# Re-spread of the prologue: chunk-level transposes interleaved with matmuls, VectorE sharing normalization, first bias and residual loads moved to the SyncE queue, and reordered VectorE tile work

A Trainium2 kernel in raw Bass for eight cores, reviewed for correctness before it was run.

## The reference

~~~python
import numpy as np
import jax
import jax.numpy as jnp
def _softmax(x, axis=-1):
    return jax.nn.softmax(x, axis=axis)
def _gelu(x):
    return jax.nn.gelu(x, approximate=True)
def _silu(x):
    return jax.nn.silu(x)
def _sigmoid(x):
    return jax.nn.sigmoid(x)
def _layernorm(x, axis=-1, eps=1e-5):
    m = jnp.mean(x, axis=axis, keepdims=True)
    v = jnp.var(x, axis=axis, keepdims=True)
    return (x - m) / jnp.sqrt(v + eps)
def _scatter_add(tgt, idx, src, axis=0):
    return tgt.at[idx].add(src)
def _segment_sum(src, seg, n):
    return jax.ops.segment_sum(src, seg, n)
kernel_name = 'mk_seq_preln_d1_jaxref_4096_51372c'
def setup_inputs(seed: int = 0):
    np.random.seed(seed)
    _w = jnp.asarray
    def _L0_attn_setup():
        import jax, jax.numpy as jnp
        import numpy as np
        B, C, L = (64, 512, 4096)
        key = jax.random.key(seed)
        x = jax.random.normal(key, (B, C, L), dtype=jnp.float32)
        return {'x': x}
    _L0_attn_in = _L0_attn_setup()
    def _L0_ffn_setup():
        import jax, jax.numpy as jnp
        import numpy as np
        B, S, DIN, DOUT = (4, 2048, 4096, 4096)
        key = jax.random.key(seed)
        k1, k2, k3 = jax.random.split(key, 3)
        x = jax.random.normal(k1, (B, S, DIN), dtype=jnp.float32)
        bound_w = 1.0 / np.sqrt(DIN)
        weight = jax.random.uniform(k2, (DOUT, DIN), minval=-bound_w, maxval=bound_w, dtype=jnp.float32)
        bias = jax.random.uniform(k3, (DOUT,), minval=-bound_w, maxval=bound_w, dtype=jnp.float32)
        kk = jnp.asarray(1.0, dtype=jnp.float32)
        aa = jnp.asarray(1.0, dtype=jnp.float32)
        return {'x': x, 'weight': weight, 'bias': bias, 'kk': kk, 'aa': aa}
    _L0_ffn_in = _L0_ffn_setup()
    _d = {
        "L0_attn_x": _L0_attn_in["x"],
        "L0_ffn_weight": _L0_ffn_in["weight"],
        "L0_ffn_bias": _L0_ffn_in["bias"],
        "L0_ffn_kk": _L0_ffn_in["kk"],
        "L0_ffn_aa": _L0_ffn_in["aa"],
    }
    _x0 = _d["L0_attn_x"]
    _d["L0_attn_x"] = jax.random.normal(jax.random.fold_in(jax.random.key(seed), 1), (1, 8192, 4096), dtype=_x0.dtype)
    del _x0
    return _d
def reference(L0_attn_x, L0_ffn_weight, L0_ffn_bias, L0_ffn_kk, L0_ffn_aa):
    def _L0_attn_ref(x):
        import jax, jax.numpy as jnp
        import numpy as np
        B, C, L = (64, 512, 4096)
        b, c, l = x.shape
        q = jnp.transpose(x, (2, 0, 1))
        scale = jnp.asarray(c, x.dtype) ** 0.5
        scores = jnp.einsum('lnc,lmc->lnm', q, q) / scale
        prob = jax.nn.softmax(scores, axis=-1)
        msg = jnp.einsum('lnm,lmc->lnc', prob, q)
        return x + jnp.transpose(msg, (1, 2, 0))
    def _L0_ffn_ref(x, weight, bias, kk, aa):
        import jax, jax.numpy as jnp
        import numpy as np
        B, S, DIN, DOUT = (4, 2048, 4096, 4096)
        w_b = aa * jnp.tanh(kk * weight)
        y = jnp.einsum('bsi,oi->bso', x, w_b)
        return y + bias
    x = L0_attn_x
    x = x + _L0_attn_ref(_layernorm(x, axis=-1))
    x = x + _L0_ffn_ref(_layernorm(x, axis=-1), L0_ffn_weight, L0_ffn_bias, L0_ffn_kk, L0_ffn_aa)
    return x
~~~

## The kernel before

This version passed the check below.

~~~python
import contextlib
import numpy as np
import ml_dtypes
import concourse.bass as bass
import concourse.mybir as mybir
from concourse.bass_utils import run_bass_kernel_spmd
F32 = mybir.dt.float32
BF16 = mybir.dt.bfloat16
I32 = mybir.dt.int32
AF = mybir.ActivationFunctionType
ALU = mybir.AluOpType
EPS = 1e-5
NCORES = 8
D = 4096
TOK = 1024
NT = TOK // 128
NO = D // 512
PPB = 16
PW = 1024
NCH = 4
CW = D // NCH
RING = 4
NBANK = 6
NRB = 4
RS_MAGIC = float(0x5F1FFFF9)
RS_A = 2.38924456
RS_C = 0.703952253
RS_B = 3.0 / (RS_C * RS_C)
RS_K = 0.5 * RS_C * RS_C * RS_C
_NC_CACHE = {}
ARRIVAL = [("x", 0), ("w", 1), ("x", 1), ("w", 3), ("x", 2), ("w", 3), ("x", 3), ("w", 3),
           ("x", 4), ("w", 3), ("x", 5), ("w", 8), ("x", 6), ("w", 6), ("x", 7)]
JOIN = [1, 4, 7, 10, 13, 16]
EARLY = 5
JOIN6 = 4
JOIN7 = 9
POOL_TILES = 6
def tensor_order():
    todo = []
    joined = []
    for p in range(PPB + 1):
        for t, j in enumerate(JOIN):
            if j == p:
                todo.append(("T", t))
                todo += [("U", t, 0, q) for q in range(p)]
                joined.append(t)
        if p < PPB:
            todo += [("U", t, 0, p) for t in joined]
    for p in range(PPB):
        for t, j in ((6, JOIN6), (7, JOIN7)):
            if j == p:
                todo.append(("T", t))
                todo += [("U", t, 0, q) for q in range(PPB)]
        todo += [("U", t, 1, p) for t in range(EARLY)]
    for ot in range(1, NO):
        for t in range(EARLY if ot == 1 else 0, NT):
            todo += [("U", t, ot, p) for p in range(PPB)]
    return todo
def build_nc():
    nc = bass.Bass("TRN2", target_bir_lowering=False)
    x_h = nc.dram_tensor("x", [TOK, D], F32, kind="ExternalInput")
    w_h = nc.dram_tensor("wpieces", [NO * PPB * 128, PW], F32, kind="ExternalInput")
    br_h = nc.dram_tensor("biasrow", [1, D], F32, kind="ExternalInput")
    kk_h = nc.dram_tensor("kk", [128, 1], F32, kind="ExternalInput")
    aa_h = nc.dram_tensor("aa", [128, 1], F32, kind="ExternalInput")
    id_h = nc.dram_tensor("ident", [128, 128], BF16, kind="ExternalInput")
    y_h = nc.dram_tensor("y", [TOK, D], F32, kind="ExternalOutput")
    es = contextlib.ExitStack()
    def sb(name, shape, dt):
        return es.enter_context(nc.sbuf_tensor(name, shape, dt))
    h2T = sb("h2T", [128, NT * D], BF16)
    wp = [sb(f"wp{i}", [128, PPB * PW], BF16) for i in range(2)]
    xs = [sb(f"xs{i}", [128, D], F32) for i in range(2)]
    h2b = sb("h2b", [128, D], BF16)
    wr = [sb(f"wr{i}", [128, PW], F32) for i in range(RING)]
    rb = [sb(f"rb{i}", [128, 512], F32) for i in range(NRB)]
    outs = [sb(f"outs{i}", [128, 512], F32) for i in range(NRB)]
    bb = [sb(f"bb{i}", [128, 512], F32) for i in range(2)]
    kk = sb("kk_sb", [128, 1], F32)
    aa = sb("aa_sb", [128, 1], F32)
    aak = sb("aak", [128, 1], F32)
    ident = sb("ident_sb", [128, 128], BF16)
    stats = sb("stats", [128, 48], F32)
    mv = [sb(f"mv{i}", [128, 2], F32) for i in range(2)]
    sc = sb("sc", [128, 8], F32)
    late = [h2T[:, (4 + 2 * i) * D:(6 + 2 * i) * D].bitcast(F32) for i in range(2)]
    x_of = [xs[0], xs[1], late[0], late[1], xs[0], xs[1], xs[0], xs[1]]
    before = {4: 0, 5: 1, 6: 4, 7: 5}
    cf = [sb(f"cf{i}", [128, 2], F32) for i in range(2)]
    s1a = sb("s1a", [128, NT], F32)
    b1a = sb("b1a", [128, NT], F32)
    acc = [es.enter_context(nc.psum_tensor(f"acc{i}", [128, 512], F32)) for i in range(NBANK)]
    ptr = [es.enter_context(nc.psum_tensor(f"ptr{i}", [128, CW], BF16)) for i in range(2)]
    def sem(name):
        return es.enter_context(nc.semaphore(name))
    s_const = sem("s_const")
    s_x = [[sem(f"s_x{i}_{c}") for c in range(NCH)] for i in range(4)]
    s_w = [sem(f"s_w{i}") for i in range(RING)]
    s_rb = [sem(f"s_rb{i}") for i in range(NRB)]
    s_bb = [sem(f"s_bb{i}") for i in range(2)]
    s_y = [sem(f"s_y{i}") for i in range(NRB)]
    s_z = [sem(f"s_z{i}") for i in range(NRB)]
    s_cf = sem("s_cf")
    s_nA = sem("s_nA")
    s_nP = sem("s_nP")
    s_tr = sem("s_tr")
    s_eA = sem("s_eA")
    s_eD = sem("s_eD")
    s_wt = sem("s_wt")
    s_grp = sem("s_grp")
    s_ev = sem("s_ev")
    todo = tensor_order()
    closed, bank_of, bank_free = [], {}, {}
    free = [(i, 0) for i in range(NBANK)]
    for u in todo:
        if u[0] == "U" and u[3] == 0:
            bank_of[u[1], u[2]], bank_free[u[1], u[2]] = free.pop(0)
        if u[0] == "U" and u[3] == PPB - 1:
            closed.append((u[1], u[2]))
            free.append((bank_of[u[1], u[2]], len(closed)))
    nth = {g: i for i, g in enumerate(closed)}
    last_of = {ot: max(nth[g] for g in closed if g[1] == ot) for ot in range(NO)}
    NG = len(closed)
    def act_chunks(t):
        return (0, 1) if t < POOL_TILES else (0, 1, 2, 3)
    nA, nP = {}, {}
    for t in range(NT):
        for c in range(NCH):
            if c in act_chunks(t):
                nA[t, c] = len(nA) + 1
            else:
                nP[t, c] = len(nP) + 1
    def wait_normalized(eng, t, c):
        if (t, c) in nA:
            eng.wait_ge(s_nA, nA[t, c])
        else:
            eng.wait_ge(s_nP, nP[t, c])
    def wait_transposed(eng, t, c):
        eng.wait_ge(s_eA if c % 2 == 0 else s_eD, 2 * t + c // 2 + 1)
    block = es.enter_context(nc.Block())
    @block.sync
    def _(sync):
        sync.dma_start(ident[:, :], id_h[:, :]).then_inc(s_const, 16)
        sync.dma_start(kk[:, :], kk_h[:, :]).then_inc(s_const, 16)
        sync.dma_start(aa[:, :], aa_h[:, :]).then_inc(s_const, 16)
        def load_x(t):
            for c in range(NCH):
                if t in before:
                    wait_normalized(sync, before[t], c)
                sync.dma_start(x_of[t][:, c * CW:(c + 1) * CW],
                               x_h[t * 128:(t + 1) * 128, c * CW:(c + 1) * CW]).then_inc(s_x[t % 4][c], 16)
        def load_w(w):
            if w >= RING:
                sync.wait_ge(s_wt, w - RING + 1)
            sync.dma_start(wr[w % RING][:, :],
                           w_h[w * 128:(w + 1) * 128, :]).then_inc(s_w[w % RING], 16)
        w = 0
        for kind, n in ARRIVAL:
            if kind == "x":
                load_x(n)
            else:
                for _ in range(n):
                    load_w(w)
                    w += 1
        while w < NO * PPB:
            load_w(w)
            w += 1
        for i in range(NG - NT, NG):
            t, ot = closed[i]
            sync.wait_ge(s_ev, i + 1)
            sync.dma_start(y_h[t * 128:(t + 1) * 128, ot * 512:(ot + 1) * 512],
                           outs[i % NRB][:, :]).then_inc(s_z[i % NRB], 16)
        for i in range(NRB):
            sync.wait_ge(s_y[i], 16 * ((NG - NT) // NRB))
            sync.wait_ge(s_z[i], 16 * (NT // NRB))
    @block.gpsimd
    def _(gpsimd):
        def normalize(t):
            gpsimd.wait_ge(s_cf, t + 1)
            for c in (2, 3):
                if t > 0:
                    gpsimd.wait_ge(s_tr, 4 * (t - 1) + c + 1)
                gpsimd.tensor_scalar(h2b[:, c * CW:(c + 1) * CW], x_of[t][:, c * CW:(c + 1) * CW],
                                     cf[t % 2][:, 0:1], cf[t % 2][:, 1:2],
                                     ALU.mult, ALU.add).then_inc(s_nP, 1)
        def load_bias(ot):
            if ot >= 2:
                gpsimd.wait_ge(s_ev, last_of[ot - 2] + 1)
            gpsimd.dma_start(bb[ot % 2][:, :],
                             bass.AP(br_h, ot * 512, [[0, 128], [1, 512]])).then_inc(s_bb[ot % 2], 16)
        def load_res(i):
            t, ot = closed[i]
            if i >= NRB:
                gpsimd.wait_ge(s_ev, i - NRB + 1)
            gpsimd.dma_start(rb[i % NRB][:, :],
                             x_h[t * 128:(t + 1) * 128, ot * 512:(ot + 1) * 512]).then_inc(s_rb[i % NRB], 16)
        for t in range(POOL_TILES):
            normalize(t)
            if t == 3:
                load_bias(0)
                load_bias(1)
                for i in range(NRB):
                    load_res(i)
        for i in range(NG):
            t, ot = closed[i]
            gpsimd.wait_ge(s_ev, i + 1)
            if i < NG - NT:
                gpsimd.dma_start(y_h[t * 128:(t + 1) * 128, ot * 512:(ot + 1) * 512],
                                 outs[i % NRB][:, :]).then_inc(s_y[i % NRB], 16)
            if i + NRB < NG:
                load_res(i + NRB)
            for o in range(2, NO):
                if last_of[o - 2] == i:
                    load_bias(o)
    @block.vector
    def _(vector):
        def rsqrt(v, y, tmp):
            vector.tensor_scalar(y.bitcast(I32), v.bitcast(I32), -0.5, RS_MAGIC, ALU.mult, ALU.add)
            vector.drain()
            vector.tensor_scalar(tmp, y, y, v, ALU.mult, ALU.mult)
            vector.drain()
            vector.scalar_tensor_tensor(y, tmp, -RS_A, y, ALU.add, ALU.mult)
            vector.drain()
            vector.tensor_scalar(tmp, y, y, v, ALU.mult, ALU.mult)
            vector.drain()
            vector.scalar_tensor_tensor(y, tmp, -RS_B, y, ALU.add, ALU.mult)
            vector.drain()
        def statistics(t):
            for c in range(NCH):
                vector.wait_ge(s_x[t % 4][c], 16 * (t // 4 + 1))
                for j in range(2):
                    k = 2 * c + j
                    vector.bn_stats(stats[:, 6 * k:6 * k + 6], x_of[t][:, 512 * k:512 * (k + 1)])
            vector.drain()
            vector.bn_aggr(mv[t % 2][:, 0:2], stats[:, 0:48])
            vector.drain()
        def coefficients(t):
            p = t % 2
            mean, var = mv[p][:, 0:1], mv[p][:, 1:2]
            v, y, tmp, s6 = sc[:, 0:1], sc[:, 1:2], sc[:, 2:3], sc[:, 3:4]
            s1 = s1a[:, t:t + 1]
            vector.tensor_scalar(v, var, EPS, None, ALU.add)
            vector.drain()
            rsqrt(v, y, tmp)
            vector.tensor_scalar(s1, y, 2.0 * RS_K, 1.0, ALU.mult, ALU.add)
            vector.tensor_scalar(b1a[:, t:t + 1], y, mean, -2.0 * RS_K, ALU.mult, ALU.mult)
            vector.drain()
            vector.tensor_scalar(tmp, var, s1, s1, ALU.mult, ALU.mult)
            vector.drain()
            vector.tensor_scalar(v, tmp, EPS, None, ALU.add)
            vector.drain()
            rsqrt(v, y, tmp)
            if t >= 2:
                for c in range(NCH):
                    wait_normalized(vector, t - 2, c)
            vector.tensor_scalar(cf[p][:, 0:1], y, s1, aak[:, :], ALU.mult, ALU.mult)
            vector.drain()
            vector.tensor_scalar(cf[p][:, 1:2], cf[p][:, 0:1], mean, -1.0,
                                 ALU.mult, ALU.mult).then_inc(s_cf, 1)
        def evict_transposed(t):
            for c in (1, 3):
                vector.wait_ge(s_tr, 4 * t + c + 1)
                vector.tensor_copy(h2T[:, t * D + c * CW:t * D + (c + 1) * CW],
                                   ptr[1][:, :]).then_inc(s_eD, 1)
        def evict(i):
            t, ot = closed[i]
            r, o = rb[i % NRB], outs[i % NRB]
            vector.wait_ge(s_rb[i % NRB], 16 * (i // NRB + 1))
            vector.wait_ge(s_bb[ot % 2], 16 * (ot // 2 + 1))
            vector.scalar_tensor_tensor(r[:, :], r[:, :], s1a[:, t:t + 1], bb[ot % 2][:, :],
                                        ALU.mult, ALU.add)
            vector.drain()
            if i >= NG - NT + NRB:
                vector.wait_ge(s_z[i % NRB], 16 * ((i - NG + NT) // NRB))
            elif i >= NRB:
                vector.wait_ge(s_y[i % NRB], 16 * (i // NRB))
            vector.wait_ge(s_grp, i + 1)
            vector.scalar_tensor_tensor(o[:, :], acc[bank_of[t, ot]][:, :], b1a[:, t:t + 1], r[:, :],
                                        ALU.add, ALU.add).then_inc(s_ev, 1)
        vector.wait_ge(s_const, 48)
        vector.tensor_scalar(aak[:, :], aa[:, :], RS_K, None, ALU.mult)
        done = 0
        statistics(0)
        for t in range(NT):
            coefficients(t)
            if t + 1 < NT:
                statistics(t + 1)
            evict_transposed(t)
            upto = todo.index(("T", t))
            n = sum(1 for u in todo[:upto] if u[0] == "U" and u[3] == PPB - 1)
            while done < n:
                evict(done)
                done += 1
        while done < NG:
            evict(done)
            done += 1
    @block.scalar
    def _(scalar):
        def tanh_piece(w):
            ot, p = divmod(w, PPB)
            if p == 0 and ot >= 2:
                scalar.wait_ge(s_grp, last_of[ot - 2] + 1)
            scalar.wait_ge(s_w[w % RING], 16 * (w // RING + 1))
            scalar.activation(wp[ot % 2][:, p * PW:(p + 1) * PW], wr[w % RING][:, :],
                              AF.Tanh, bias=0.0, scale=kk[:, :]).then_inc(s_wt, 1)
        def normalize(t):
            scalar.wait_ge(s_cf, t + 1)
            for c in act_chunks(t):
                if t > 0:
                    scalar.wait_ge(s_tr, 4 * (t - 1) + c + 1)
                scalar.activation(h2b[:, c * CW:(c + 1) * CW], x_of[t][:, c * CW:(c + 1) * CW],
                                  AF.Identity, bias=cf[t % 2][:, 1:2],
                                  scale=cf[t % 2][:, 0:1]).then_inc(s_nA, 1)
        def evict_transposed(t):
            for c in (0, 2):
                scalar.wait_ge(s_tr, 4 * t + c + 1)
                scalar.copy(h2T[:, t * D + c * CW:t * D + (c + 1) * CW],
                            ptr[0][:, :]).then_inc(s_eA, 1)
        scalar.wait_ge(s_const, 48)
        w = 0
        tile = 0
        for kind, n in ARRIVAL:
            if kind == "w":
                for _ in range(n):
                    tanh_piece(w)
                    w += 1
                normalize(tile)
                evict_transposed(tile)
                tile += 1
        normalize(tile)
        evict_transposed(tile)
        while w < NO * PPB:
            tanh_piece(w)
            w += 1
    @block.tensor
    def _(tensor):
        tensor.wait_ge(s_const, 48)
        for _ in range(60):
            tensor.matmul(acc[0][:, 0:128], ident[:, :], ident[:, :], start=True, stop=True)
        seen_w = 0
        seen_t = set()
        for u in todo:
            if u[0] == "T":
                t = u[1]
                for c in range(NCH):
                    wait_normalized(tensor, t, c)
                    i = 4 * t + c
                    if i >= 2:
                        wait_transposed(tensor, (i - 2) // 4, (i - 2) % 4)
                    for q in range(8):
                        mm = tensor.transpose(ptr[i % 2][:, q * 128:(q + 1) * 128],
                                              h2b[:, c * CW + q * 128:c * CW + (q + 1) * 128], ident[:, :])
                    mm.then_inc(s_tr, 1)
                continue
            _, t, ot, p = u
            if ot * PPB + p >= seen_w:
                seen_w = ot * PPB + p + 1
                tensor.wait_ge(s_wt, seen_w)
            if (t, p // 4) not in seen_t:
                seen_t.add((t, p // 4))
                wait_transposed(tensor, t, p // 4)
            if p == 0 and bank_free[t, ot]:
                tensor.wait_ge(s_ev, bank_free[t, ot])
            for q in range(2):
                k = 2 * p + q
                mm = tensor.matmul(acc[bank_of[t, ot]][:, :],
                                   h2T[:, t * D + k * 128:t * D + (k + 1) * 128],
                                   wp[ot % 2][:, k * 512:(k + 1) * 512],
                                   start=(k == 0), stop=(k == 2 * PPB - 1))
            if p == PPB - 1:
                mm.then_inc(s_grp, 1)
    es.close()
    return nc
def kernel(L0_attn_x, L0_ffn_weight, L0_ffn_bias, L0_ffn_kk, L0_ffn_aa):
    x = np.asarray(L0_attn_x, np.float32).reshape(8192, D)
    W = np.asarray(L0_ffn_weight, np.float32)
    bias = np.asarray(L0_ffn_bias, np.float32)
    kk_v = np.float32(np.asarray(L0_ffn_kk))
    aa_v = np.float32(np.asarray(L0_ffn_aa))
    wpieces = np.ascontiguousarray(
        W.T.reshape(PPB, 2, 128, NO, 512).transpose(3, 0, 2, 1, 4).reshape(NO * PPB * 128, PW))
    biasrow = np.ascontiguousarray(bias.reshape(1, D))
    kk_b = np.full((128, 1), kk_v, np.float32)
    aa_b = np.full((128, 1), aa_v, np.float32)
    ident = np.eye(128, dtype=ml_dtypes.bfloat16)
    if "nc" not in _NC_CACHE:
        _NC_CACHE["nc"] = build_nc()
    nc = _NC_CACHE["nc"]
    in_maps = []
    for c in range(NCORES):
        in_maps.append({
            "x": x[c * TOK:(c + 1) * TOK, :],
            "wpieces": wpieces,
            "biasrow": biasrow,
            "kk": kk_b,
            "aa": aa_b,
            "ident": ident,
        })
    res = run_bass_kernel_spmd(nc, in_maps, core_ids=list(range(NCORES)))
    out = np.concatenate([np.asarray(r["y"]) for r in res.results], axis=0)
    return out.reshape(1, 8192, D).astype(np.float32, copy=False)
~~~

## The change

The change aims to start matmuls earlier and keep TensorE busy while token tiles arrive. Each tile's transposes are split into four chunks with accumulating matmuls between them, and tiles join the first output block sooner. VectorE takes a share of the normalization. The constants move to the ScalarE queue, and the first bias and residual loads move to the SyncE queue with their own semaphores. VectorE now finishes pending output groups before it handles the next tile.

~~~diff
--- before.py
+++ after.py
@@ -28,31 +28,39 @@
 RS_B = 3.0 / (RS_C * RS_C)
 RS_K = 0.5 * RS_C * RS_C * RS_C
 _NC_CACHE = {}
 ARRIVAL = [("x", 0), ("w", 1), ("x", 1), ("w", 3), ("x", 2), ("w", 3), ("x", 3), ("w", 3),
-           ("x", 4), ("w", 3), ("x", 5), ("w", 8), ("x", 6), ("w", 6), ("x", 7)]
-JOIN = [1, 4, 7, 10, 13, 16]
+           ("x", 4), ("w", 3), ("b", 2), ("r", 4), ("x", 5), ("w", 8), ("x", 6), ("w", 6), ("x", 7)]
+JOIN = [0, 3, 6, 9, 12]
 EARLY = 5
 JOIN6 = 4
 JOIN7 = 9
-POOL_TILES = 6
 def tensor_order():
     todo = []
     joined = []
-    for p in range(PPB + 1):
-        for t, j in enumerate(JOIN):
-            if j == p:
-                todo.append(("T", t))
-                todo += [("U", t, 0, q) for q in range(p)]
-                joined.append(t)
-        if p < PPB:
-            todo += [("U", t, 0, p) for t in joined]
+    def join(t, ready, filler):
+        todo.extend([("T", t, 0), ("T", t, 1)])
+        todo.extend(filler[:4])
+        todo.append(("T", t, 2))
+        todo.extend(filler[4:])
+        todo.extend(("U", t, 0, q) for q in ready if q < 4)
+        todo.append(("T", t, 3))
+        todo.extend(("U", t, 0, q) for q in ready if q >= 4)
     for p in range(PPB):
-        for t, j in ((6, JOIN6), (7, JOIN7)):
-            if j == p:
-                todo.append(("T", t))
-                todo += [("U", t, 0, q) for q in range(PPB)]
-        todo += [("U", t, 1, p) for t in range(EARLY)]
+        filler = [("U", t, 0, p) for t in joined]
+        if p in JOIN:
+            t = len(joined)
+            join(t, range(p + 1), filler)
+            joined.append(t)
+        else:
+            todo += filler
+    join(5, range(PPB), [])
+    for p in range(PPB):
+        filler = [("U", t, 1, p) for t in range(EARLY)]
+        if p in (JOIN6, JOIN7):
+            join(6 if p == JOIN6 else 7, range(PPB), filler)
+        else:
+            todo += filler
     for ot in range(1, NO):
         for t in range(EARLY if ot == 1 else 0, NT):
             todo += [("U", t, ot, p) for p in range(PPB)]
     return todo
@@ -93,8 +101,11 @@
     ptr = [es.enter_context(nc.psum_tensor(f"ptr{i}", [128, CW], BF16)) for i in range(2)]
     def sem(name):
         return es.enter_context(nc.semaphore(name))
     s_const = sem("s_const")
+    s_r0 = [sem(f"s_r0{i}") for i in range(NRB)]
+    s_b0 = [sem(f"s_b0{i}") for i in range(2)]
+    s_nD = sem("s_nD")
     s_x = [[sem(f"s_x{i}_{c}") for c in range(NCH)] for i in range(4)]
     s_w = [sem(f"s_w{i}") for i in range(RING)]
     s_rb = [sem(f"s_rb{i}") for i in range(NRB)]
     s_bb = [sem(f"s_bb{i}") for i in range(2)]
@@ -120,30 +131,22 @@
             free.append((bank_of[u[1], u[2]], len(closed)))
     nth = {g: i for i, g in enumerate(closed)}
     last_of = {ot: max(nth[g] for g in closed if g[1] == ot) for ot in range(NO)}
     NG = len(closed)
-    def act_chunks(t):
-        return (0, 1) if t < POOL_TILES else (0, 1, 2, 3)
-    nA, nP = {}, {}
+    norm_of, norm_count = {}, {}
     for t in range(NT):
-        for c in range(NCH):
-            if c in act_chunks(t):
-                nA[t, c] = len(nA) + 1
-            else:
-                nP[t, c] = len(nP) + 1
+        for c, e in enumerate("ADPP" if t < 6 else "ADAD"):
+            norm_of[t, c] = e, sum(1 for v in norm_of.values() if v[0] == e) + 1
     def wait_normalized(eng, t, c):
-        if (t, c) in nA:
-            eng.wait_ge(s_nA, nA[t, c])
-        else:
-            eng.wait_ge(s_nP, nP[t, c])
+        e, n = norm_of[t, c]
+        eng.wait_ge({"A": s_nA, "D": s_nD, "P": s_nP}[e], n)
+    def normalizes(t, e):
+        return [c for c in range(NCH) if norm_of[t, c][0] == e]
     def wait_transposed(eng, t, c):
         eng.wait_ge(s_eA if c % 2 == 0 else s_eD, 2 * t + c // 2 + 1)
     block = es.enter_context(nc.Block())
     @block.sync
     def _(sync):
-        sync.dma_start(ident[:, :], id_h[:, :]).then_inc(s_const, 16)
-        sync.dma_start(kk[:, :], kk_h[:, :]).then_inc(s_const, 16)
-        sync.dma_start(aa[:, :], aa_h[:, :]).then_inc(s_const, 16)
         def load_x(t):
             for c in range(NCH):
                 if t in before:
                     wait_normalized(sync, before[t], c)
@@ -157,8 +160,17 @@
         w = 0
         for kind, n in ARRIVAL:
             if kind == "x":
                 load_x(n)
+            elif kind == "b":
+                for o in range(n):
+                    sync.dma_start(bb[o][:, :],
+                                   bass.AP(br_h, o * 512, [[0, 128], [1, 512]])).then_inc(s_b0[o], 16)
+            elif kind == "r":
+                for i in range(n):
+                    t, ot = closed[i]
+                    sync.dma_start(rb[i][:, :], x_h[t * 128:(t + 1) * 128,
+                                                    ot * 512:(ot + 1) * 512]).then_inc(s_r0[i], 16)
             else:
                 for _ in range(n):
                     load_w(w)
                     w += 1
@@ -176,32 +188,25 @@
     @block.gpsimd
     def _(gpsimd):
         def normalize(t):
             gpsimd.wait_ge(s_cf, t + 1)
-            for c in (2, 3):
+            for c in normalizes(t, "P"):
                 if t > 0:
                     gpsimd.wait_ge(s_tr, 4 * (t - 1) + c + 1)
                 gpsimd.tensor_scalar(h2b[:, c * CW:(c + 1) * CW], x_of[t][:, c * CW:(c + 1) * CW],
                                      cf[t % 2][:, 0:1], cf[t % 2][:, 1:2],
                                      ALU.mult, ALU.add).then_inc(s_nP, 1)
         def load_bias(ot):
-            if ot >= 2:
-                gpsimd.wait_ge(s_ev, last_of[ot - 2] + 1)
+            gpsimd.wait_ge(s_ev, last_of[ot - 2] + 1)
             gpsimd.dma_start(bb[ot % 2][:, :],
                              bass.AP(br_h, ot * 512, [[0, 128], [1, 512]])).then_inc(s_bb[ot % 2], 16)
         def load_res(i):
             t, ot = closed[i]
-            if i >= NRB:
-                gpsimd.wait_ge(s_ev, i - NRB + 1)
+            gpsimd.wait_ge(s_ev, i - NRB + 1)
             gpsimd.dma_start(rb[i % NRB][:, :],
                              x_h[t * 128:(t + 1) * 128, ot * 512:(ot + 1) * 512]).then_inc(s_rb[i % NRB], 16)
-        for t in range(POOL_TILES):
+        for t in range(6):
             normalize(t)
-            if t == 3:
-                load_bias(0)
-                load_bias(1)
-                for i in range(NRB):
-                    load_res(i)
         for i in range(NG):
             t, ot = closed[i]
             gpsimd.wait_ge(s_ev, i + 1)
             if i < NG - NT:
@@ -242,10 +247,10 @@
             vector.tensor_scalar(v, var, EPS, None, ALU.add)
             vector.drain()
             rsqrt(v, y, tmp)
             vector.tensor_scalar(s1, y, 2.0 * RS_K, 1.0, ALU.mult, ALU.add)
+            vector.drain()
             vector.tensor_scalar(b1a[:, t:t + 1], y, mean, -2.0 * RS_K, ALU.mult, ALU.mult)
-            vector.drain()
             vector.tensor_scalar(tmp, var, s1, s1, ALU.mult, ALU.mult)
             vector.drain()
             vector.tensor_scalar(v, tmp, EPS, None, ALU.add)
             vector.drain()
@@ -256,18 +261,30 @@
             vector.tensor_scalar(cf[p][:, 0:1], y, s1, aak[:, :], ALU.mult, ALU.mult)
             vector.drain()
             vector.tensor_scalar(cf[p][:, 1:2], cf[p][:, 0:1], mean, -1.0,
                                  ALU.mult, ALU.mult).then_inc(s_cf, 1)
+            vector.drain()
+            for c in normalizes(t, "D"):
+                if t > 0:
+                    vector.wait_ge(s_tr, 4 * (t - 1) + c + 1)
+                vector.tensor_scalar(h2b[:, c * CW:(c + 1) * CW], x_of[t][:, c * CW:(c + 1) * CW],
+                                     cf[p][:, 0:1], cf[p][:, 1:2], ALU.mult, ALU.add).then_inc(s_nD, 1)
         def evict_transposed(t):
             for c in (1, 3):
                 vector.wait_ge(s_tr, 4 * t + c + 1)
                 vector.tensor_copy(h2T[:, t * D + c * CW:t * D + (c + 1) * CW],
                                    ptr[1][:, :]).then_inc(s_eD, 1)
         def evict(i):
             t, ot = closed[i]
             r, o = rb[i % NRB], outs[i % NRB]
-            vector.wait_ge(s_rb[i % NRB], 16 * (i // NRB + 1))
-            vector.wait_ge(s_bb[ot % 2], 16 * (ot // 2 + 1))
+            if i < NRB:
+                vector.wait_ge(s_r0[i], 16)
+            else:
+                vector.wait_ge(s_rb[i % NRB], 16 * (i // NRB))
+            if ot < 2:
+                vector.wait_ge(s_b0[ot], 16)
+            else:
+                vector.wait_ge(s_bb[ot % 2], 16 * (ot // 2))
             vector.scalar_tensor_tensor(r[:, :], r[:, :], s1a[:, t:t + 1], bb[ot % 2][:, :],
                                         ALU.mult, ALU.add)
             vector.drain()
             if i >= NG - NT + NRB:
@@ -279,19 +296,17 @@
                                         ALU.add, ALU.add).then_inc(s_ev, 1)
         vector.wait_ge(s_const, 48)
         vector.tensor_scalar(aak[:, :], aa[:, :], RS_K, None, ALU.mult)
         done = 0
-        statistics(0)
         for t in range(NT):
-            coefficients(t)
-            if t + 1 < NT:
-                statistics(t + 1)
-            evict_transposed(t)
-            upto = todo.index(("T", t))
+            upto = todo.index(("T", t, 0))
             n = sum(1 for u in todo[:upto] if u[0] == "U" and u[3] == PPB - 1)
             while done < n:
                 evict(done)
                 done += 1
+            statistics(t)
+            coefficients(t)
+            evict_transposed(t)
         while done < NG:
             evict(done)
             done += 1
     @block.scalar
@@ -304,9 +319,9 @@
             scalar.activation(wp[ot % 2][:, p * PW:(p + 1) * PW], wr[w % RING][:, :],
                               AF.Tanh, bias=0.0, scale=kk[:, :]).then_inc(s_wt, 1)
         def normalize(t):
             scalar.wait_ge(s_cf, t + 1)
-            for c in act_chunks(t):
+            for c in normalizes(t, "A"):
                 if t > 0:
                     scalar.wait_ge(s_tr, 4 * (t - 1) + c + 1)
                 scalar.activation(h2b[:, c * CW:(c + 1) * CW], x_of[t][:, c * CW:(c + 1) * CW],
                                   AF.Identity, bias=cf[t % 2][:, 1:2],
@@ -315,8 +330,11 @@
             for c in (0, 2):
                 scalar.wait_ge(s_tr, 4 * t + c + 1)
                 scalar.copy(h2T[:, t * D + c * CW:t * D + (c + 1) * CW],
                             ptr[0][:, :]).then_inc(s_eA, 1)
+        scalar.dma_start(ident[:, :], id_h[:, :]).then_inc(s_const, 16)
+        scalar.dma_start(kk[:, :], kk_h[:, :]).then_inc(s_const, 16)
+        scalar.dma_start(aa[:, :], aa_h[:, :]).then_inc(s_const, 16)
         scalar.wait_ge(s_const, 48)
         w = 0
         tile = 0
         for kind, n in ARRIVAL:
@@ -340,18 +358,17 @@
         seen_w = 0
         seen_t = set()
         for u in todo:
             if u[0] == "T":
-                t = u[1]
-                for c in range(NCH):
-                    wait_normalized(tensor, t, c)
-                    i = 4 * t + c
-                    if i >= 2:
-                        wait_transposed(tensor, (i - 2) // 4, (i - 2) % 4)
-                    for q in range(8):
-                        mm = tensor.transpose(ptr[i % 2][:, q * 128:(q + 1) * 128],
-                                              h2b[:, c * CW + q * 128:c * CW + (q + 1) * 128], ident[:, :])
-                    mm.then_inc(s_tr, 1)
+                _, t, c = u
+                wait_normalized(tensor, t, c)
+                i = 4 * t + c
+                if i >= 2:
+                    wait_transposed(tensor, (i - 2) // 4, (i - 2) % 4)
+                for q in range(8):
+                    mm = tensor.transpose(ptr[i % 2][:, q * 128:(q + 1) * 128],
+                                          h2b[:, c * CW + q * 128:c * CW + (q + 1) * 128], ident[:, :])
+                mm.then_inc(s_tr, 1)
                 continue
             _, t, ot, p = u
             if ot * PPB + p >= seen_w:
                 seen_w = ot * PPB + p + 1
~~~

## The check

The check is the build for the chip, then a run in the instruction-level simulator with its race detector on. The run must end, and the outputs must be finite and agree with the reference within bounds. The ways it can end:

A. it passes
B. a data race: two accesses to the same memory (SBUF, PSUM or DRAM) that nothing orders, a PSUM bank conflict among them
C. a semaphore race: a wait that different increments can meet, or an increment or clear that is not ordered with a wait and can change what the wait sees
D. deadlock or hang: instructions wait on each other for ever, whether the build finds the cycle, the simulator stops, or the run times out
E. NaN or inf turns up in an output or on the way
F. wrong values: finite, but they differ from the reference by more than the check allows
G. a read of memory that was never written or still holds another tile's data, or an access out of bounds
H. the build refuses the kernel: no space, an operand or instruction that the hardware rules do not allow, or a check of the builder such as low-precision accumulation
I. the chip stops the program with an error

## The review, before the run

**VectorE and GpSimd order around tile 5 (least trusted).** The VectorE loop now runs `evict(done)` for every group closed before `("T", t, 0)`, and only then `statistics(t)` and `coefficients(t)`. The old loop ran `coefficients(t)` first.

- With `JOIN = [0, 3, 6, 9, 12]`, tiles 0 to 4 are joined by p=12. At p=15 the five groups (0,0) to (4,0) close, and `join(5, ...)` comes after them.
- For t=1 to 4, n is 0. For t=5, n is 5, so VectorE runs `evict(0)` to `evict(4)` before `coefficients(5)`.
- `evict(0)` to `evict(3)` wait on `s_r0[i]` and `s_b0[0]`, which SyncE feeds. They can finish.
- `evict(4)` has i = NRB. It executes `vector.wait_ge(s_rb[i % NRB], 16 * (i // NRB))`, which is `s_rb[0] >= 16`.
- The only increment that can meet this is GpSimd's `load_res(4)`, issued at i=0 of its `for i in range(NG)` loop.
- That loop starts only after `for t in range(6): normalize(t)`. `normalize(5)` opens with `gpsimd.wait_ge(s_cf, t + 1)`, so it needs `s_cf >= 6`.
- `s_cf` rises once per `coefficients(t)`. Before `coefficients(5)` it stands at 5, and `coefficients(5)` sits behind `evict(4)` on VectorE.

VectorE therefore waits for GpSimd and GpSimd waits for VectorE. A second wait in `evict(4)` closes the same cycle: `s_y[0] >= 16` needs GpSimd's first output DMA, which is also behind `normalize(5)`.

The other engines follow. ScalarE stops in `normalize(5)` after tanh piece 20. TensorE stops at `T(5,0)`. SyncE stops at weight 25, which needs `s_wt >= 22` while only 21 pieces are done. Four residual buffers cannot cover five groups. The old order published `s_cf` = 6 before the first evict, so it did not have this cycle.

**Progress before that point.** Tile joins match ScalarE's sequence. `T(1,0)` follows U p=2, and ScalarE normalizes tile 1 after pieces 1 to 3. Tiles 2, 3 and 4 match in the same way at p=6, 9 and 12. Each `T(t,3)` needs earlier pieces, `s_eD` and the normalization of its own chunk. No earlier stall was found.

**Checked and found safe:**
- `h2b` chunks: each writer waits `s_tr >= 4*(t-1)+c+1`, the new VectorE writer included, and TensorE waits on the matching `norm_of` count. T entries stay in increasing order, so the `s_tr` values hold.
- `ptr` reuse: TensorE waits for the eviction of chunk i-2.
- PSUM: six accumulator banks and two transpose banks. (5,0) takes the unused sixth bank, and later groups wait on `s_ev` through `bank_free`.
- x buffers: reloads wait per chunk on the right engine's count. `late[0]` and `late[1]` are overwritten only after transposes that followed the normalization of tiles 2 and 3.
- `cf`: rewritten only after all chunks of tile t-2. VectorE drains before reading its own new `cf`.
- The moved drain in `coefficients`: `s1` is drained before `tmp` reads it, and drains stand between `b1a`'s read of `y` and the rewrite of `y`.
- New semaphores: `s_r0` and `s_b0` each carry one DMA. The `s_rb` and `s_bb` thresholds drop by one round, consistently with the removed loads.
- `s_const`: three DMAs, and every wait is for the full 48.
- `rb` and `bb` refills by GpSimd wait on `s_ev`, which orders them after the SyncE loads and their readers.
- Tuple indexing: T entries have three fields, and every `u[3]` is guarded by `u[0] == "U"`.
- The formulas and shapes are unchanged. The semaphore total is about 50.

Chances: A 3%, B 1%, C 1%, D 93%, E 0.3%, F 0.7%, G 0.5%, H 0.4%, I 0.1%.
Forecast: D

## The result

The version deadlocked.

~~~text
DeadlockException: Deadlock detected!
simulate(): machine quiescent with 5 timeline(s) still parked — deadlock:
  core 0 I-138: parked on SemWait { wait: SyncWait { sync_type: semaphore, id: 148, ant_name: Some("s_wt"), wait_mode: sem_ge_imm, wait_value: Some(22), wait_reg: None }, receive_overhead_ns: 0 }
  core 0 I-1647: parked on SemWait { wait: SyncWait { sync_type: semaphore, id: 142, ant_name: Some("s_cf"), wait_mode: sem_ge_imm, wait_value: Some(6), wait_reg: None }, receive_overhead_ns: 4 }
  core 0 I-2349: parked on SemWait { wait: SyncWait { sync_type: semaphore, id: 143, ant_name: Some("s_nA"), wait_mode: sem_ge_imm, wait_value: Some(6), wait_reg: None }, receive_overhead_ns: 12 }
  core 0 I-401: parked on SemWait { wait: SyncWait { sync_type: semaphore, id: 142, ant_name: Some("s_cf"), wait_mode: sem_ge_imm, wait_value: Some(6), wait_reg: None }, receive_overhead_ns: 8 }
  core 0 I-967: parked on SemWait { wait: SyncWait { sync_type: semaphore, id: 128, ant_name: Some("s_rb0"), wait_mode: sem_ge_imm, wait_value: Some(16), wait_reg: None }, receive_overhead_ns: 11 }
  Core 0: DVE waits for PL, PL waits for DVE.
  Core 0: DVE is stuck at I-967 (EventSemaphore, just before kernel.py:287): s_rb0 (Sem128) is 0 and must be >= 16. PL I-409 (DMACopy, kernel.py:205) would add 16, but comes 8 instructions after I-401, where PL is stuck; 14 more instructions would add to it.
  Core 0: PL is stuck at I-401 (EventSemaphore, just before kernel.py:195): s_cf (Sem142) is 5 and must be >= 6. DVE I-1024 (TensorScalarPtr, kernel.py:263) would add 1, but comes 57 instructions after I-967, where DVE is stuck; 2 more instructions would add to it.
  Core 0: SP is stuck at I-138 (EventSemaphore, just before kernel.py:158): s_wt (Sem148) is 21 and must be >= 22. ACT I-1655 (Activation, kernel.py:319) would add 1, but comes 8 instructions after I-1647, where ACT is stuck; 106 more instructions would add to it.
  Core 0: PE is stuck at I-2349 (EventSemaphore, just before kernel.py:368): s_nA (Sem143) is 5 and must be >= 6. ACT I-1649 (Activation, kernel.py:326) would add 1, but comes 2 instructions after I-1647, where ACT is stuck; 4 more instructions would add to it.
  Core 0: ACT is stuck at I-1647 (EventSemaphore, just before kernel.py:326): s_cf (Sem142) is 5 and must be >= 6. DVE I-1024 (TensorScalarPtr, kernel.py:263) would add 1, but comes 57 instructions after I-967, where DVE is stuck; 2 more instructions would add to it.
~~~

## The repair

A later version passed the same check. Against the failing version:

~~~diff
--- before.py
+++ after.py
@@ -30,7 +30,7 @@
 _NC_CACHE = {}
 ARRIVAL = [("x", 0), ("w", 1), ("x", 1), ("w", 3), ("x", 2), ("w", 3), ("x", 3), ("w", 3),
            ("x", 4), ("w", 3), ("b", 2), ("r", 4), ("x", 5), ("w", 8), ("x", 6), ("w", 6), ("x", 7)]
-JOIN = [0, 3, 6, 9, 12]
+JOIN = [0, 3, 6, 9, 12, 15]
 EARLY = 5
 JOIN6 = 4
 JOIN7 = 9
@@ -53,7 +53,6 @@
             joined.append(t)
         else:
             todo += filler
-    join(5, range(PPB), [])
     for p in range(PPB):
         filler = [("U", t, 1, p) for t in range(EARLY)]
         if p in (JOIN6, JOIN7):
~~~

## Which parts matter

Each of these was run through the same check:

- only the part of the repair at lines 33 to 33 (from `JOIN = [0, 3, 6, 9, 12]`) of the failing version: deadlocked, as before
- only the part of the repair at lines 56 to 56 (from `join(5, range(PPB), [])`) of the failing version: was refused by the build ("ValueError: ('T', 5, 0) is not in list /   line 403, in kernel: _NC_CACHE["nc"] = build_nc() /   line 219, in build_nc: @block.vector")

## Why

**The lines.** Three pieces of the code meet.

- The schedule: `JOIN = [0, 3, 6, 9, 12]` with `join(5, range(PPB), [])` after the loop. Tiles 0 to 4 finish output block 0 at p=15, so five groups close before `("T", 5, 0)`.
- The VectorE loop: the evictions counted by `upto = todo.index(("T", t, 0))` now come before `statistics(t)` and `coefficients(t)`.
- GpSimd: `for t in range(6): normalize(t)` comes before `for i in range(NG)`, which holds every `load_res` and every `s_y` store. This order is old. The change moved the first four residual loads and the first two bias loads to SyncE.

**The count.** For t=1 to 4 no group has closed yet, so n is 0. At t=5, n is 5. `evict(0)` to `evict(3)` need only `s_r0`, `s_b0` and `s_grp`. `evict(4)` executes `vector.wait_ge(s_rb[i % NRB], 16 * (i // NRB))`, that is `s_rb0` at 16. No other VectorE wait asks `s_rb0` for 16 (`evict(8)` asks for 32), so I-967 is this wait.

**The cycle, in code order.**

- VectorE: the wait in `evict(4)` comes first and `coefficients(5)` after it. That call holds the sixth increment of `s_cf`.
- GpSimd: the wait `s_cf >= 6` in `normalize(5)` comes first and `load_res(4)` after it. That DMA holds the first increment of `s_rb0`.

Each engine's wait stands ahead of the increment that the other needs. The tool reports this pair: `s_rb0 (Sem128) is 0 and must be >= 16`, with the DMA eight instructions past GpSimd's stop, and `s_cf (Sem142) is 5 and must be >= 6`, with the increment 57 instructions past VectorE's stop.

The other three engines are downstream. ScalarE is in `normalize(5)` after 21 tanh pieces. TensorE wants `s_nA` at 6 for `T(5,0)`. SyncE wants `s_wt` at 22 before weight 25.

**The repair.** With 15 added to `JOIN` and the separate `join(5, ...)` removed, tile 5 joins at p=15. `("T", 5, 0)` and `("T", 5, 1)` are emitted ahead of the p=15 filler. No group has closed before `("T", 5, 0)`, so n is 0 at t=5 and `coefficients(5)` runs before any eviction. The first evictions, six of them, come at t=6. GpSimd can then finish its last `normalize` and reach `load_res`. The cycle is gone, so this is a cure and not a silenced check.

**Both lines are needed.**

- The removal alone drops tile 5's transposes and its first output block from the schedule. The build refused it: `('T', 5, 0) is not in list`.
- The `JOIN` entry alone deadlocked. Its message is not printed. By counting, tile 5 then joins twice, and the duplicate overwrites `bank_of[5, 0]` with bank 0 and `bank_free[5, 0]` with 1. TensorE would wait for `s_ev >= 1` at `U(5,0,0)`, ahead of `T(5,3)`. VectorE would wait in `evict_transposed(5)` for `T(5,3)`, ahead of `evict(0)`. That is another cycle, and no run shown confirms it.

**Not settled.** Keeping the failing schedule and running `coefficients(t)` before the evictions should also break the cycle, as should moving `load_res(4)` and the first store ahead of `normalize(5)`. Both are not run.

## On a chip

The same hang is to be expected on a chip. The Trainium skill's "Debugging Trainium Hangs" lists an unsatisfiable set of semaphore waits as a cause of hangs, and the code gives both engines a wait that stands ahead of the other's increment; no chip run is shown.

## The review in hindsight

The review named the fault before the run, and the tool bears it out on all five engines. The deciding step was counting groups against loads: "so VectorE runs `evict(0)` to `evict(4)` before `coefficients(5)`", followed by finding that the first rise of `s_rb[0]` comes from `load_res(4)`, behind `normalize(5)`. It placed waiter and increment in code order on both engines before calling it a cycle.

Its predicted values match the message: `s_rb` at 16, `s_cf` at 5 of 6, `s_wt` at 21 of 22. It also explained why the earlier version passed, since `coefficients(5)` came before the first eviction there. The second obstacle it found, `s_y[0] >= 16`, is real by the code but was never reached, because the `s_rb` wait comes first. No real flaw shows in the steps that carried the forecast.

## What to carry to other kernels

When a change reorders work within one engine's stream, list for each wait the engine that supplies it and what that engine must pass first; here a wait moved ahead of the increment that its own supplier was waiting for. Count how many items the preloaded buffers cover: four residual slots let four evictions through, and the fifth needed a refill from an engine that was still blocked. When a generated schedule decides how much work precedes a step, compute that number for every trip, and change the entries that define the schedule together, since either half of this repair alone failed.
